# A change to a kernel

A Trainium2 kernel in raw Bass. Each change is traced through the code before it is run; then its result is given, and at the end why.

## The inputs

From the reference program:

~~~python
kernel_name = 'mk_gnn_resnorm_d1_gnn_r16_0762b3'
~~~

The reference program's inputs, by name, type and shape:

~~~text
x: float32 [512, 768]
src: int32 [16896]
dst: int32 [16896]
L0_gnn_W1: float32 [768, 6144]
L0_gnn_a_src1: float32 [8, 768]
L0_gnn_a_dst1: float32 [8, 768]
L0_gnn_b1: float32 [6144]
L0_gnn_W2: float32 [6144, 768]
L0_gnn_a_src2: float32 [1, 768]
L0_gnn_a_dst2: float32 [1, 768]
L0_gnn_b2: float32 [768]
~~~

## The kernel

This version passes the check below. Parts that the changes do not touch are left out, as marked.

~~~python
import concourse.bass as bass
from concourse import mybir
# ... lines 3 to 9 stand in the diff
    HALF = D // 2
    EJ = E // 128
    GROUPS = [27, 27, 26, 26, 26]
    STARTS = [sum(GROUPS[:g]) for g in range(len(GROUPS) + 1)]
    OHR = 11
    FIELD = 4096
# ... lines 16 to 36 stand in the diff
    def on_act(j):
# ... lines 38 to 41 left out
    with ctx:
        def sem(name):
            return ctx.enter_context(nc.semaphore(name))
        def sb(name, shape, dt, where=ctx):
            return where.enter_context(nc.sbuf_tensor(name, shape, dt))
# ... lines 47 to 58 stand in the diff
        idn = sb("idn", [128, 128], f32)
        oner = sb("oner", [128, 2], f32r)
        b1s = sb("b1s", [128, H * FT], f32)
# ... lines 62 to 68 left out
        with ExitStack() as c1:
            W1h = sb("W1h", [128, FT, D], f32r, c1)
            W1l = sb("W1l", [128, FT, D], f32r, c1)
        c2 = ctx.enter_context(ExitStack())
        xr = sb("xr", [128, NT, D], f32, c2)
        res = sb("res", [128, NT, D], f32, c2)
# ... lines 75 to 84 left out
        with ExitStack() as c3:
# ... lines 86 to 94 left out
            ioi = sb("ioi", [128, N], i32, c3)
            iof = sb("iof", [128, N], f16, c3)
# ... lines 97 to 104 stand in the diff
        y2 = sb("y2", [128, N], f32)
        gh = sb("gh", [128, FT, N], f32r)
        gl = sb("gl", [128, FT, N], f32r)
        ys = [L[:, 0, :], L[:, 1, :], y2[:, :]]
# ... lines 109 to 138 stand in the diff
            return (s_ohsa, ACT_J.index(j) + 1) if on_act(j) else (s_ohsd, DVE_J.index(j) + 1)
        def Pl_value(h, t):
            if h == 0:
                return (s_Pd, t // 2 + 1) if t % 2 else (s_Pl, t // 2 + 1)
            return s_Pl, 2 + 4 * (h - 1) + t + 1
# ... lines 144 to 152 stand in the diff
                return s_h32, 8 * h + n + 1
            if kind == "as":
                return s_amx, NT * h + NT
            if kind == "r2":
                return s_L, NT * (h + n) + NT
            if kind == "r1":
                return s_lk, NT * (h + n) + NT
            if kind == "den":
                return s_rb0, h + 1
            if kind == "A":
                return s_y, FT * h + n + 1
            return s_dn0, h + 1
# ... lines 165 to 184 stand in the diff
            def load_abc(h):
                if h > 1:
# ... lines 187 to 200 stand in the diff
                    load_raw("w2", h - 1, k)
# ... lines 202 to 220 left out
        def scalar_program(e):
# ... lines 222 to 232 left out
                e.activation(ohs[:, r, :], dist[:, z, :], ACT.Relu, bias=wf[:, j:j + 1], scale=nwf[:, j:j + 1]).then_inc(s_ohsa, 1)
# ... lines 234 to 278 stand in the diff
                            e.wait_ge(s_as02, h + 1)
                            for s, v in free:
# ... lines 281 to 290 left out
            def high_sum(h):
                s, v = sum_value(h)
                e.wait_ge(s, v)
                if h:
                    e.wait_ge(s_C, FT * (h - 1) + 1)
                e.copy(gh[:, 0, :], L[:, 0, :] if h else y2[:, :]).then_inc(s_smh, 1)
# ... lines 297 to 313 left out
            e.mul(nuf[:, :], uf[:, :], -1.0).then_inc(s_nu, 1)
            e.mul(nwf[:, :], wf[:, :], -1.0).then_inc(s_nu, 1)
            for j in range(OHR):
# ... lines 317 to 369 stand in the diff
                    high_w2(h - 1, 5)
                    scores(h, h, 0, NT, ring_bank("r2", h, 0), (gl_value(h - 1, FT - 1), (s_g, FT * h)), 3 * h + 2)
# ... lines 372 to 374 left out
                    high_sum(h)
                for c in range(FT):
# ... lines 377 to 385 stand in the diff
                high_g(h, FT - 1)
            high_w2(H - 1, 4)
# ... lines 388 to 418 left out
        def vector_program(e):
            def one_hot(j):
# ... lines 421 to 425 left out
                    e.wait_ge(s_hist, 2 * (j - OHR) + 2)
# ... lines 427 to 439 stand in the diff
                    if n and (h < H or t or not i):
                        e.wait_ge(s_asd, n if h < H else n - 1 if t else n)
                    e.tensor_tensor_reduce(
                        out=(junk2 if h == H and i else junk)[:, :], in0=get, in1=a_ap[:, i, :], op0=ALU.mult, op1=ALU.add,
                        scale=1.0, scalar=0.0, accum_out=asd[:, h % 2, i, t:t + 1]).then_inc(s_asd, 1)
# ... lines 445 to 453 stand in the diff
                n = 2 * h if h < H else 2 * H + lo
# ... lines 455 to 473 left out
            def scores(h, n, lo, hi, b1k, bc):
                d0, d1 = 128 * lo, 128 * hi
# ... lines 476 to 492 left out
            def low_P(n, t, d0, d1):
                e.wait_ge(s_Ph, NT * n + t + 1)
                e.tensor_tensor(Pl[:, t, d0:d1], L[:, t, d0:d1], Ph[:, t, d0:d1].bitcast(f32), ALU.subtract).then_inc(s_Pd, 1)
            def low_sum(h):
                e.wait_ge(s_smh, h + 1)
                e.tensor_tensor(gl[:, 0, :], L[:, 0, :] if h else y2[:, :], gh[:, 0, :].bitcast(f32), ALU.subtract).then_inc(s_sml, 1)
            def reciprocals(h, bank):
                e.wait_ge(s_den, h + 1)
                e.tensor_scalar(rb[:, :], bank[:, :], EPS, None, ALU.add).then_inc(s_rb0, 1)
                e.wait_ge(s_rb0, h + 1)
                e.reciprocal(rb[:, :], rb[:, :]).then_inc(s_rb, 1)
            def scale_A(h, c):
                m = FT * h + c
# ... lines 506 to 515 stand in the diff
                yt, et = ys[c % NY], exs[c % 2]
                e.wait_ge(s_ex, m + 1)
                e.tensor_scalar(et, et, 1.0, 1.0, ALU.min, ALU.subtract).then_inc(s_em, 1)
                e.wait_ge(s_em, m + 1)
                e.scalar_tensor_tensor(out=yt, in0=yt, scalar=b1s[:, m:m + 1], in1=et, op0=ALU.add, op1=ALU.max).then_inc(s_g, 1)
# ... lines 521 to 526 stand in the diff
            e.tensor_copy(df[:, :], di[:, :]).then_inc(s_key, 1)
            e.wait_ge(s_src, 16)
            e.tensor_scalar(up[:, :], si[:, :], 256.0, 1.0, ALU.is_ge, ALU.mult).then_inc(s_key, 1)
            e.wait_ge(s_key, 2)
            e.scalar_tensor_tensor(out=uf[:, :], in0=up[:, :], scalar=-256.0, in1=si[:, :], op0=ALU.mult, op1=ALU.add).then_inc(s_key, 1)
            e.tensor_scalar(wf[:, :], up[:, :], float(FIELD - 1), 1.0, ALU.mult, ALU.add).then_inc(s_key, 1)
# ... lines 533 to 562 stand in the diff
            low_sum(0)
            low_P(0, 1, 0, N)
# ... lines 565 to 607 stand in the diff
                e.tensor_tensor(xr[:, t, :], xr[:, t, :], b2b[:, :], ALU.add).then_inc(s_xb, 1)
# ... lines 609 to 629 left out
            for part, bank in ((0, O[3]), (1, ring_bank("r1", H, 1))):
                d0, d1 = 256 * part, 256 * part + 256
# ... lines 632 to 634 left out
            def tail_denom(part):
                lo = 2 * part
# ... lines 637 to 643 left out
            def residual(d, i):
                ob, lo, hi = D_pieces(d)[i]
# ... lines 646 to 653 left out
            def stats(d, i):
                lo, hi = D_pieces(d)[i][1:]
# ... lines 656 to 661 left out
            for d in range(NT):
# ... lines 663 to 676 left out
                if d < NT - 1:
                    e.scalar_tensor_tensor(
                        out=rs[:, d, 0:1], in0=mv[:, d, 0:1], scalar=-1.0, in1=rs[:, d, 1:2], op0=ALU.mult, op1=ALU.mult).then_inc(s_nm, 1)
                else:
# ... lines 681 to 695 stand in the diff
                e.tensor_tensor(W1l[:, k, :], Wr[:, n, :], W1h[:, k, :].bitcast(f32), ALU.subtract).then_inc(s_w1l, 1)
            def low_w2(h, k):
                n, _ = raw_slot("w2", h, k)
                m = FT * h + k
                e.wait_ge(s_w2h, m + 1)
                e.tensor_tensor(W2l[:, m % N2, :], Wr[:, n, :], W2h[:, m % N2, :].bitcast(f32), ALU.subtract).then_inc(s_w2l, 1)
# ... lines 702 to 710 stand in the diff
                        e.wait_ge(*low(a))
                        e.wait_ge(*low(b))
                    else:
                        e.wait_ge(s_sm, 3 * n + 2)
                    e.tensor_tensor(L[:, a, d0:d1], L[:, a, d0:d1], L[:, b, d0:d1], ALU.add).then_inc(s_sm, 1)
# ... lines 716 to 718 left out
            e.affine_select(
                out=idn[:, :], in_=idn[:, :], compare_op=ALU.not_equal, fill=1.0, base=0,
# ... lines 721 to 758 stand in the diff
                low_w2(H - 1, k)
            e.wait_ge(s_B, 8 * H)
            e.memset(epc[:, :], LN_EPS).then_inc(s_eps, 1)
            for t in range(NT):
                e.wait_ge(s_hh, NT * H + t + 1)
                e.tensor_tensor(hl[:, t, :], res[:, t, :], hh[:, t, :].bitcast(f32), ALU.subtract).then_inc(s_hl8, 1)
            for part in range(2):
# ... lines 766 to 777 stand in the diff
                    if between and f == 3:
                        between()
                    if t == 0 and c == 0:
                        e.wait_ge(s_w1h, FT * h + f + 1)
# ... lines 782 to 794 stand in the diff
                r = j % OHR
                if j == STARTS[g] and g > 1:
                    e.wait_ge(s_ji, 2 * (g - 2) + 2)
# ... lines 798 to 806 left out
            def sources(h, ready):
                bank = take("as", h, 0)
                e.wait_ge(s_asd, ready)
                broadcast(bank, asd[:, h % 2, 0, :], range(NT))
            def targets(h, lo, hi, banks, ready):
                e.wait_ge(s_r12, ready)
                for i, bank in zip((1, 0), banks):
# ... lines 814 to 831 stand in the diff
                        e.wait_ge(s_Ph, NT * h + t + 1)
                    e.matmul(bank[:, :], hh[:, t, cs], Ph[:, t, :], start=t == 0, stop=False)
                    if c == 0:
                        e.wait_ge(*Pl_value(h, t))
                    e.matmul(bank[:, :], hh[:, t, cs], Pl[:, t, :], start=False, stop=False)
                    if c == 0:
# ... lines 838 to 849 stand in the diff
                    elif p == 1:
                        e.wait_ge(s_w2l, m + 1)
                    else:
# ... lines 853 to 897 stand in the diff
                stage_C(H - 1, c)
# ... lines 899 to 905 left out
            def stage_D(d, t, i):
                ob, lo, hi = D_pieces(d)[i]
# ... lines 908 to 923 left out
                if t == NT - 1:
# ... lines 925 to 931 stand in the diff
# ... lines 932 to 972 left out
~~~

## The check

Each version is built for the chip and then run in the instruction-level simulator with its race detector on. The run must end, and the outputs must be finite and agree with the reference within bounds. A version can fail by a data race, a semaphore race, a deadlock, NaN or inf, wrong values, a read of memory that it has not written, or a refusal by the build. The simulator fills memory that was never written with NaN and refuses most reads of bytes that still belong to an earlier tile. The race detector takes semaphore waits and drains, with what follows from them, as order. Queue order serves between TensorE's matmuls and transposes, except in the row-tile case below; on another engine it does not order a compute instruction's write after an earlier compute instruction's read, whatever the distance. It also counts as data races, when nothing orders them, two engines on one PSUM bank and 32-partition quadrant, reads included; two matmuls from different row tiles of one tiling mode into one bank and quadrant; and two Pool instructions in which different Q7 cores both read or both write the same 16 partitions, the cores being counted from each operand's start partition. A wait on an engine's compute instruction covers its earlier compute instructions. Most reads of SBUF or PSUM bytes last written under another tensor's name are refused, padding included.

## Change 1, to the kernel above

~~~diff
--- before.py
+++ after.py
@@ -3,7 +3,7 @@
 from contextlib import ExitStack
 def gat_resnorm_kernel(nc, x, xT, src, dst, W1, as1, ad1, b1c, W2, as2, ad2, b2, out):
     f32, f32r, bf16 = mybir.dt.float32, mybir.dt.float32r, mybir.dt.bfloat16
-    i32, f16 = mybir.dt.int32, mybir.dt.float16
+    i32, u16, f16 = mybir.dt.int32, mybir.dt.uint16, mybir.dt.float16
     ALU, ACT = mybir.AluOpType, mybir.ActivationFunctionType
     N, D, H, E = 512, 768, 8, 16896
     NT, FT = N // 128, D // 128
@@ -16,21 +16,22 @@
     SLOPE, EPS, LN_EPS, BIG = 0.2, 1e-16, 1e-5, 1e30
     NR, N2, NY, LASTC = 5, 4, 3, 3
     EV, DE = 4, 12
-    B_AT = [54 + 6 * i for i in range(8)]
-    W_AT = [97 + 4 * i for i in range(6)]
-    LOADS = [key for k in range(FT) for key in (("x", 0, k), ("w1", 0, k))]
-    LOADS += [("w1", 1, k) for k in range(FT)] + [("w2", 0, k) for k in range(FT)] + [("w1", 2, k) for k in range(FT)]
-    for h in range(2, H):
+    EARLY = 3
+    X_AT = [11 + 7 * k for k in range(6)]
+    B_AT = [48 + 4 * i for i in range(8)] + [83 + 5 * i for i in range(8)]
+    LOADS = [("w1", 0, k) for k in range(FT - 1)]
+    LOADS += [("w1", h, k) for h in (1, 2) for k in range(FT)] + [("w2", 0, k) for k in range(FT)]
+    LOADS += [("w1", 3, k) for k in range(FT)] + [("w2", 1, k) for k in range(FT)]
+    for h in range(EARLY, H):
         LOADS += [("w2", h - 1, k) for k in range(FT)]
         LOADS += [("w1", h + 1, k) for k in range(FT) if h + 1 < H]
     LOADS += [("w2", H - 1, k) for k in range(FT)]
     LOAD_AT = {key: i for i, key in enumerate(LOADS)}
     def raw_slot(*key):
         return LOAD_AT[key] % NR, 16 * (LOAD_AT[key] // NR + 1)
-    RING = [("B", 0, n) for n in range(8)] + [("B", 1, 0), ("B", 1, 1), ("B", 1, 2), ("as", 0, 0), ("B", 1, 3)]
-    RING += [("r2", 0, 0), ("r1", 0, 0)] + [("A", 0, c) for c in range(FT)]
+    RING = [("B", h, n) for h in range(EARLY) for n in range(8)] + [("A", 0, 4), ("A", 0, 5)]
     for h in range(1, H):
-        RING += [("B", h, n) for n in range(8) if h > 1]
+        RING += [("B", h, n) for n in range(8) if h >= EARLY]
         RING += [("as", h, 0), ("r2", h, 0), ("r1", h, 0), ("den", h, 0)] + [("A", h, c) for c in range(FT)]
     RING += [("as", H, 0), ("r2", H, 1), ("r1", H, 1), ("tail", 0, 0), ("tail", 1, 0)]
     RING_AT = {use: i for i, use in enumerate(RING)}
@@ -47,12 +48,16 @@
         xTh = sb("xTh", [128, FT, N], f32r)
         xTl = sb("xTl", [128, FT, N], f32r)
         CT = sb("CT", [128, NT, N], f32)
+        with ExitStack() as c4:
+            Wx = sb("Wx", [128, D], f32, c4)
         Mk = sb("Mk", [128, NT, N], bf16)
         Wr = sb("Wr", [128, NR, D], f32)
         W2h = sb("W2h", [128, N2, D], f32r)
         W2l = sb("W2l", [128, N2, D], f32r)
         h32 = sb("h32", [128, 2, D], f32)
         hh = sb("hh", [128, NT, D], f32r)
+        with ExitStack() as c5:
+            xin = sb("xin", [128, FT, N], f32, c5)
         hl = sb("hl", [128, NT, D], f32r)
         abc = sb("abc", [128, 2, 2, D], f32)
         rb = sb("rb", [128, N], f32)
@@ -97,8 +102,6 @@
             ohd = sb("ohd", [128, OHR, N], bf16, c3)
             ohs = sb("ohs", [128, OHR, 256], bf16, c3)
             ji = sb("ji", [128, 2, 2, N], i32, c3)
-            jf = sb("jf", [128, 2, 2, N], i32, c3)
-            cnt = sb("cnt", [128, 2, 2, N], i32, c3)
         L = sb("L", [128, NT, N], f32)
         Ph = sb("Ph", [128, NT, N], f32r)
         Pl = sb("Pl", [128, NT, N], f32r)
@@ -109,30 +112,34 @@
         exs = [L[:, 2, :], L[:, 3, :]]
         O = [ctx.enter_context(nc.psum_tensor(f"O{i}", [128, 512], f32)) for i in range(6)]
         R = [ctx.enter_context(nc.psum_tensor(f"R{i}", [128, 512], f32)) for i in range(2)]
+        OWN = {("as", 0, 0): O[4], ("r2", 0, 0): O[0], ("r1", 0, 0): O[1], ("den", 0, 0): O[5],
+               ("A", 0, 0): O[2], ("A", 0, 1): O[3], ("A", 0, 2): O[0], ("A", 0, 3): O[1]}
         def ring_bank(*use):
-            return R[RING_AT[use] % 2]
+            return OWN[use] if use in OWN else R[RING_AT[use] % 2]
+        hs = nc.dram_tensor("h_rows", (2, NT, 128, D), f32, kind="Internal").ap()
         def Ocols(t):
             return [(O[t][:, 0:512], 0, 512), (O[4 + t // 2][:, 256 * (t % 2):256 * (t % 2) + 256], 512, 768)]
         def D_pieces(d):
             return [(O[d][:, 0:512], 0, 512), (O[4 + d % 2][:, 0:256], 512, 768)]
         PIECES = [[(0, *Ocols(0)[1]), (1, *Ocols(1)[1])], [(0, *Ocols(0)[0])], [(1, *Ocols(1)[0])],
                   [(2, *Ocols(2)[1]), (3, *Ocols(3)[1])], [(2, *Ocols(2)[0])], [(3, *Ocols(3)[0])]]
-        held = [h32[:, 0, :], h32[:, 1, :], res[:, 2, :], res[:, 3, :]]
         outv = out.rearrange("(t p) f -> p t f", p=128)
         s_src, s_dst, s_b1, s_out = sem("s_src"), sem("s_dst"), sem("s_b1"), sem("s_out")
         s_wr = [sem(f"s_wr{i}") for i in range(NR)]
+        s_xin, s_wx = [sem(f"s_xin{k}") for k in range(FT)], sem("s_wx")
+        s_sto, s_rel = [sem("s_sto0"), sem("s_sto1")], [sem("s_rel0"), sem("s_rel1")]
         s_abc = [sem(f"s_abc{i}") for i in range(4)]
         s_xr, s_b2, s_a2 = sem("s_xr"), sem("s_b2"), [sem("s_a20"), sem("s_a21")]
         s_io, s_cst, s_eps, s_iof, s_key, s_nu = (sem(n) for n in ("s_io", "s_cst", "s_eps", "s_iof", "s_key", "s_nu"))
         s_ohd, s_ohsd, s_ds, s_ohsa, s_hist = (sem(n) for n in ("s_ohd", "s_ohsd", "s_ds", "s_ohsa", "s_hist"))
-        s_ji, s_jf, s_cnt, s_CT, s_CTt, s_mk = (sem(n) for n in ("s_ji", "s_jf", "s_cnt", "s_CT", "s_CTt", "s_mk"))
+        s_ji, s_CT, s_CTt, s_mk = (sem(n) for n in ("s_ji", "s_CT", "s_CTt", "s_mk"))
         s_xh, s_xl, s_w1h, s_w1l, s_w2h, s_w2l = (sem(n) for n in ("s_xh", "s_xl", "s_w1h", "s_w1l", "s_w2h", "s_w2l"))
         s_B, s_h32, s_hh, s_hl, s_asd = (sem(n) for n in ("s_B", "s_h32", "s_hh", "s_hl", "s_asd"))
         s_as02, s_bc, s_amx, s_zm, s_mc, s_r12 = (sem(n) for n in ("s_as02", "s_bc", "s_amx", "s_zm", "s_mc", "s_r12"))
         s_L, s_lk, s_exp, s_P, s_Ph, s_Pl, s_Pd = (sem(n) for n in ("s_L", "s_lk", "s_exp", "s_P", "s_Ph", "s_Pl", "s_Pd"))
         s_sm, s_sd, s_smh, s_sml, s_den, s_rb0, s_rb = (sem(n) for n in ("s_sm", "s_sd", "s_smh", "s_sml", "s_den", "s_rb0", "s_rb"))
-        s_A, s_y, s_ex, s_em, s_g, s_gh, s_gl, s_gl0, s_C = (
-            sem(n) for n in ("s_A", "s_y", "s_ex", "s_em", "s_g", "s_gh", "s_gl", "s_gl0", "s_C"))
+        s_A, s_y, s_ex, s_em, s_g, s_gh, s_gl, s_C = (
+            sem(n) for n in ("s_A", "s_y", "s_ex", "s_em", "s_g", "s_gh", "s_gl", "s_C"))
         s_xb, s_hl8, s_prt, s_D, s_dn0, s_dn = (sem(n) for n in ("s_xb", "s_hl8", "s_prt", "s_D", "s_dn0", "s_dn"))
         s_res, s_st, s_mv, s_sq, s_rs, s_nm, s_fin = (sem(n) for n in ("s_res", "s_st", "s_mv", "s_sq", "s_rs", "s_nm", "s_fin"))
         def oh_value(j):
@@ -144,9 +151,11 @@
         def Pl_tail(part, t):
             return (s_Pd, 2 + 2 * part + t // 2 + 1) if t % 2 else (s_Pl, 30 + 2 * part + t // 2 + 1)
         def gl_value(h, c):
-            return (s_gl0, c + 1) if h == 0 else (s_gl, FT * (h - 1) + c + 1)
+            return s_gl, FT * h + c + 1
         def sum_value(h):
-            return (s_sd, 3 * h + 3) if h < 2 else (s_sm, 3 * (h - 1))
+            return (s_sm, 3 * h) if h else (s_sd, 3)
+        def w1_tile(h, k):
+            return (W2h[:, k, :], W2l[:, k, :]) if h == 1 and k < N2 else (W1h[:, k, :], W1l[:, k, :])
         def released(use):
             kind, h, n = use
             if kind == "B":
@@ -165,20 +174,15 @@
         def sync_program(e):
             e.dma_start(si[:, :], src.rearrange("(p j) -> p j", p=128)).then_inc(s_src, 16)
             e.dma_start(di[:, :], dst.rearrange("(p j) -> p j", p=128)).then_inc(s_dst, 16)
-            e.dma_start(b1s[:, :], b1c).then_inc(s_b1, 16)
             def load_raw(kind, h, k):
                 n = LOAD_AT[kind, h, k]
                 if n >= NR:
                     was, wh, wk = LOADS[n - NR]
-                    if was == "x":
-                        e.wait_ge(s_xl, wk + 1)
-                    elif was == "w1":
+                    if was == "w1":
                         e.wait_ge(s_w1l, FT * wh + wk + 1)
                     else:
                         e.wait_ge(s_w2l, FT * wh + wk + 1)
-                if kind == "x":
-                    e.dma_start(Wr[:, n % NR, 0:N], xT[128 * k:128 * k + 128, :]).then_inc(s_wr[n % NR], 16)
-                elif kind == "w1":
+                if kind == "w1":
                     e.dma_start(Wr[:, n % NR, :], W1[128 * k:128 * k + 128, D * h:D * h + D]).then_inc(s_wr[n % NR], 16)
                 else:
                     e.dma_start(Wr[:, n % NR, :], W2[D * h + 128 * k:D * h + 128 * k + 128, :]).then_inc(s_wr[n % NR], 16)
@@ -187,14 +191,56 @@
                     e.wait_ge(s_asd, 8 * (h - 2) + 8)
                 for i, a in enumerate((as1, ad1)):
                     e.dma_start(abc[:, h % 2, i, :], a[h:h + 1, :].broadcast_to([128, D])).then_inc(s_abc[2 * (h % 2) + i], 16)
+            def store_h(h, t):
+                e.wait_ge(s_h32, 8 * h + 2 * t + 2)
+                e.dma_start(hs[h - 1, t, :, :], h32[:, t % 2, :]).then_inc(s_sto[t % 2], 16)
+            def reload_h(h, t):
+                e.wait_ge(s_sto[t % 2], 64)
+                if h > 1 or t > 1:
+                    e.wait_ge(s_hl, NT * h + t - 1)
+                e.dma_start(h32[:, t % 2, :], hs[h - 1, t, :, :]).then_inc(s_rel[t % 2], 16)
+            for k in range(FT):
+                e.dma_start(xin[:, k, :], xT[128 * k:128 * k + 128, :]).then_inc(s_xin[k], 16)
+                if k < FT - 1:
+                    load_raw("w1", 0, k)
+                else:
+                    e.dma_start(Wx[:, :], W1[128 * k:128 * k + 128, 0:D]).then_inc(s_wx, 16)
             load_abc(0)
+            e.dma_start(b1s[:, :], b1c).then_inc(s_b1, 16)
             load_abc(1)
-            for key in LOADS[:22]:
-                load_raw(*key)
+            for h in (1, 2):
+                for k in range(FT):
+                    load_raw("w1", h, k)
+            store_h(1, 0)
+            for k in range(3):
+                load_raw("w2", 0, k)
+            for t in range(1, NT):
+                store_h(1, t)
             load_abc(2)
-            for key in LOADS[22:30]:
-                load_raw(*key)
-            for h in range(2, H):
+            load_raw("w2", 0, 3)
+            load_raw("w2", 0, 4)
+            store_h(2, 0)
+            load_raw("w2", 0, 5)
+            load_raw("w1", 3, 0)
+            store_h(2, 1)
+            load_raw("w1", 3, 1)
+            store_h(2, 2)
+            store_h(2, 3)
+            reload_h(1, 0)
+            reload_h(1, 1)
+            load_raw("w1", 3, 2)
+            reload_h(1, 2)
+            reload_h(1, 3)
+            for k in range(3, FT):
+                load_raw("w1", 3, k)
+            reload_h(2, 0)
+            reload_h(2, 1)
+            for k in range(FT):
+                load_raw("w2", 1, k)
+            load_abc(3)
+            reload_h(2, 2)
+            reload_h(2, 3)
+            for h in range(EARLY, H):
                 if h + 1 < H:
                     load_abc(h + 1)
                 for k in range(FT):
@@ -234,45 +280,60 @@
             def evict(g):
                 e.wait_ge(s_hist, 2 * STARTS[g + 1])
                 if g > 1:
-                    e.wait_ge(s_jf, 2 * (g - 1))
+                    e.wait_ge(s_CT, 2 * (g - 1))
                 for b in range(2):
-                    e.copy(ji[:, g % 2, b, :], O[2 * (g % 2) + b][:, :]).then_inc(s_ji, 1)
+                    e.mul(ji[:, g % 2, b, :], O[2 * (g % 2) + b][:, :], 65536.0 / FIELD).then_inc(s_ji, 1)
             def high_x(k):
-                n, v = raw_slot("x", 0, k)
-                e.wait_ge(s_wr[n], v)
-                e.copy(xTh[:, k, :], Wr[:, n, 0:N]).then_inc(s_xh, 1)
+                e.wait_ge(s_xin[k], 16)
+                e.copy(xTh[:, k, :], xin[:, k, :]).then_inc(s_xh, 1)
             def high_w1(h, k):
-                n, v = raw_slot("w1", h, k)
-                if h == 2 and k == 0:
-                    e.wait_ge(s_hl, NT + 4)
-                if h:
+                if h == 1 and k >= N2 or h == 2 and k < N2:
+                    e.wait_ge(s_B, 8)
+                elif h > 1:
                     e.wait_ge(s_B, 8 * h)
-                e.wait_ge(s_wr[n], v)
-                e.copy(W1h[:, k, :], Wr[:, n, :]).then_inc(s_w1h, 1)
+                if h == 0 and k == FT - 1:
+                    e.wait_ge(s_wx, 16)
+                    e.copy(w1_tile(h, k)[0], Wx[:, :]).then_inc(s_w1h, 1)
+                else:
+                    n, v = raw_slot("w1", h, k)
+                    e.wait_ge(s_wr[n], v)
+                    e.copy(w1_tile(h, k)[0], Wr[:, n, :]).then_inc(s_w1h, 1)
             def high_w2(h, k):
                 n, v = raw_slot("w2", h, k)
                 m = FT * h + k
                 if m >= N2:
                     e.wait_ge(s_C, m - N2 + 1)
+                else:
+                    e.wait_ge(s_B, 16)
                 e.wait_ge(s_wr[n], v)
                 e.copy(W2h[:, m % N2, :], Wr[:, n, :]).then_inc(s_w2h, 1)
             def evict_B(h, t, c):
-                m = NT * h + t
-                if m >= 2 and c == 0:
-                    e.wait_ge(s_hl, m - 1 if h != 2 or t > 1 else NT + t + 1)
+                if c == 0 and (h or t > 1):
+                    m = NT * h + t - 2
+                    if m < NT or h >= EARLY:
+                        e.wait_ge(s_hl, m + 1)
+                    else:
+                        e.wait_ge(s_sto[t % 2], 16 * ((m - NT) // 2 + 1))
+                        if m < 2 * NT:
+                            e.wait_ge(s_asd, 2 * m + 2)
                 e.wait_ge(s_B, 8 * h + 2 * t + c + 1)
                 e.copy(h32[:, t % 2, HALF * c:HALF * c + HALF], ring_bank("B", h, 2 * t + c)[:, 0:HALF]).then_inc(s_h32, 1)
-            def high_h(h, t, get, ready):
+            def high_h(h, t):
                 if h and t == 0:
                     e.wait_ge(s_A, FT * h)
-                e.wait_ge(s_h32, ready)
-                e.copy(hh[:, t, :], get).then_inc(s_hh, 1)
+                if 0 < h < EARLY:
+                    e.wait_ge(s_rel[t % 2], 32 * (h - 1) + 16 * (t // 2 + 1))
+                else:
+                    e.wait_ge(s_h32, 8 * h + 2 * t + 2)
+                e.copy(hh[:, t, :], h32[:, t % 2, :]).then_inc(s_hh, 1)
             def scaled_as(h, ready):
                 e.wait_ge(s_asd, ready)
                 e.mul(as02[:, :], asd[:, h % 2, 0, :], SLOPE).then_inc(s_as02, 1)
-            def scores(h, n, lo, hi, b2k, free, bc):
+            def scores(h, n, lo, hi, b2k, free, bc, between=None):
                 d0, d1 = 128 * lo, 128 * hi
                 for u in range(NT + 2):
+                    if between:
+                        between(u)
                     if u < NT:
                         if u == 0:
                             e.wait_ge(s_bc, bc)
@@ -317,53 +378,70 @@
                 if on_act(j):
                     one_hot(j)
             for j in range(EJ):
-                if j in B_AT:
-                    t, c = divmod(B_AT.index(j), 2)
-                    evict_B(0, t, c)
-                    if c:
-                        high_h(0, t, h32[:, t % 2, :], 2 * t + 2)
+                if j in X_AT:
+                    high_x(X_AT.index(j))
+                    high_w1(0, X_AT.index(j))
+                if j - 1 in B_AT:
+                    h, n = divmod(B_AT.index(j - 1), 8)
+                    evict_B(h, n // 2, n % 2)
+                    if h == 0 and n % 2:
+                        high_h(0, n // 2)
+                if j in B_AT[2:6]:
+                    high_w1(1, B_AT[2:6].index(j))
+                if j - 2 == B_AT[7]:
+                    high_w1(1, 4)
+                    high_w1(1, 5)
+                if j in B_AT[9:13]:
+                    high_w1(2, B_AT[9:13].index(j))
+                if j - 2 == B_AT[15]:
+                    high_w1(2, 4)
+                    high_w1(2, 5)
                 if j + OHR < EJ and on_act(j + OHR):
                     one_hot(j + OHR)
                 if j - EV in STARTS[1:5]:
                     evict(STARTS.index(j - EV) - 1)
-                if j % 4 == 1 and j // 4 < 2 * FT:
-                    if j % 8 == 1:
-                        high_x(j // 8)
+            evict(len(GROUPS) - 1)
+            high_w2(0, 0)
+            evict_B(2, 0, 0)
+            high_w2(0, 1)
+            evict_B(2, 0, 1)
+            high_w2(0, 2)
+            scaled_as(0, 8)
+            evict_B(2, 1, 0)
+            evict_B(2, 1, 1)
+            def head_2(u):
+                if u in (2, 4):
+                    evict_B(2, 2, u // 2 - 1)
+            scores(0, 0, 0, NT, ring_bank("r2", 0, 0), (), 2, head_2)
+            evict_B(2, 3, 0)
+            high_sum(0)
+            high_w2(0, 3)
+            evict_B(2, 3, 1)
+            for h in range(H):
+                if 0 < h < EARLY:
+                    high_h(h, 0)
+                    high_h(h, 1)
+                    if h == 1:
+                        high_w2(0, 4)
+                        high_w2(0, 5)
+                        high_w1(3, 0)
+                        high_w1(3, 1)
                     else:
-                        high_w1(0, j // 8)
-                if j in W_AT:
-                    high_w1(1, W_AT.index(j))
-            evict(len(GROUPS) - 1)
-            evict_B(1, 0, 0)
-            evict_B(1, 0, 1)
-            evict_B(1, 1, 0)
-            scaled_as(0, 8)
-            evict_B(1, 1, 1)
-            scores(0, 0, 0, NT, ring_bank("r2", 0, 0), (), 2)
-            high_sum(0)
-            for t in (2, 3):
-                for c in range(2):
-                    e.wait_ge(s_B, 16)
-                    e.copy(res[:, t, HALF * c:HALF * c + HALF], O[2 * t - 4 + c][:, 0:HALF]).then_inc(s_h32, 1)
-            for h in range(H):
-                if h == 1:
-                    for c in range(FT):
-                        if c == 0:
-                            scaled_as(1, 16)
-                        if c == 2:
-                            scores(1, 1, 0, NT, ring_bank("r2", 1, 0), (gl_value(0, FT - 1), (s_g, FT)), 5)
-                            for t in range(NT):
-                                high_h(1, t, held[t], 12 if t < 2 else 16)
-                            high_sum(1)
-                        if c + 4 < FT:
-                            high_w2(0, c + 4)
-                    for k in range(4):
-                        high_w1(2, k)
-                if h > 1:
+                        for k in range(2, FT):
+                            high_w2(1, k)
+                        high_h(2, 2)
+                        high_h(2, 3)
+                    scaled_as(h, 8 * h + 8)
+                    scores(h, h, 0, NT, ring_bank("r2", h, 0), (gl_value(h - 1, FT - 1), (s_g, FT * h)), 3 * h + 2)
+                    if h == 1:
+                        high_h(1, 2)
+                        high_h(1, 3)
+                    high_sum(h)
+                if h >= EARLY:
                     for t in range(NT):
                         for c in range(2):
                             evict_B(h, t, c)
-                        high_h(h, t, h32[:, t % 2, :], 8 * h + 2 * t + 2)
+                        high_h(h, t)
                         high_w2(h - 1, t)
                     scaled_as(h, 8 * h + 8)
                     high_w2(h - 1, 4)
@@ -377,9 +455,12 @@
                     exp_y(h, c)
                     if c:
                         high_g(h, c - 1)
-                    if h == 0 and c < N2:
-                        high_w2(0, c)
-                    if 0 < h < H - 1 and c < 2:
+                    if h == 1:
+                        if c < 4:
+                            high_w1(3, c + 2)
+                        else:
+                            high_w2(1, c - 4)
+                    if EARLY <= h < H - 1 and c < 2:
                         high_w1(h + 1, 4 + c)
                     if h == H - 1 and c < N2:
                         high_w2(h, c)
@@ -427,13 +508,24 @@
                 e.tensor_scalar(ohd[:, r, :], iof[:, :], df[:, j:j + 1], None, ALU.is_equal).then_inc(s_ohd, 1)
                 if not on_act(j):
                     e.tensor_scalar(ohs[:, r, :], iof[:, 0:256], uf[:, j:j + 1], wf[:, j:j + 1], ALU.is_equal, ALU.mult).then_inc(s_ohsd, 1)
-            def decode(g):
-                to = cnt if g == 0 else jf
+            def accumulate(g):
                 e.wait_ge(s_ji, 2 * g + 2)
-                if g > 1:
-                    e.wait_ge(s_cnt, g - 1)
-                e.tensor_scalar(to[:, 0, :, :], ji[:, g % 2, :, :], FIELD - 1, None, ALU.bitwise_and).then_inc(s_jf, 1)
-                e.tensor_scalar(to[:, 1, :, :], ji[:, g % 2, :, :], 12, None, ALU.logical_shift_right).then_inc(s_jf, 1)
+                for f in range(2):
+                    part, to = jp[:, g % 2, :, :, f], cv[:, f, :, :]
+                    if g == 0:
+                        e.tensor_scalar(to, part, 1.0 if f else FIELD / 65536.0, None, ALU.mult).then_inc(s_CT, 1)
+                    else:
+                        e.wait_ge(s_CT, 2 * g + f - 1)
+                        e.scalar_tensor_tensor(
+                            out=to, in0=part, scalar=1.0 if f else FIELD / 65536.0, in1=to, op0=ALU.mult, op1=ALU.add).then_inc(s_CT, 1)
+            def low_x(k):
+                e.wait_ge(s_xh, k + 1)
+                e.tensor_tensor(xTl[:, k, :], xin[:, k, :], xTh[:, k, :].bitcast(f32), ALU.subtract).then_inc(s_xl, 1)
+            def low_w1(h, k):
+                raw = Wx[:, :] if h == 0 and k == FT - 1 else Wr[:, raw_slot("w1", h, k)[0], :]
+                hi, lo = w1_tile(h, k)
+                e.wait_ge(s_w1h, FT * h + k + 1)
+                e.tensor_tensor(lo, raw, hi.bitcast(f32), ALU.subtract).then_inc(s_w1l, 1)
             def sums_h(h, t, get, a_ap):
                 for i in range(2):
                     n = 8 * h + 2 * t + i
@@ -445,9 +537,9 @@
             def wait_abc(h):
                 for i in range(2):
                     e.wait_ge(s_abc[2 * (h % 2) + i], 16 * (h // 2 + 1))
-            def low_h(h, t, get):
+            def low_h(h, t):
                 e.wait_ge(s_hh, NT * h + t + 1)
-                e.tensor_tensor(hl[:, t, :], get, hh[:, t, :].bitcast(f32), ALU.subtract).then_inc(s_hl, 1)
+                e.tensor_tensor(hl[:, t, :], h32[:, t % 2, :], hh[:, t, :].bitcast(f32), ALU.subtract).then_inc(s_hl, 1)
             def maxima(h, lo, hi, bank):
                 par = h % 2
                 ad = asd[:, par, 1, lo:hi]
@@ -506,10 +598,6 @@
                 e.wait_ge(s_A, m + 1)
                 if c == 0:
                     e.wait_ge(s_rb, h + 1)
-                if h == 0 and c >= NY:
-                    e.wait_ge(s_gl0, c - NY + 1)
-                if h == 1 and c < NY:
-                    e.wait_ge(s_gl0, FT)
                 e.tensor_tensor(ys[c % NY], ring_bank("A", h, c)[:, :], rb[:, :], ALU.mult).then_inc(s_y, 1)
             def elu(h, c):
                 m = FT * h + c
@@ -521,6 +609,8 @@
             def low_g(h, c):
                 e.wait_ge(s_gh, FT * h + c + 1)
                 e.tensor_tensor(gl[:, c, :], ys[c % NY], gh[:, c, :].bitcast(f32), ALU.subtract).then_inc(s_gl, 1)
+            cv = CT[:, :, :].rearrange("p (f b) n -> p f b n", f=2)
+            jp = ji[:, :, :, :].bitcast(u16).rearrange("p g b (n f) -> p g b n f", f=2)
             e.wait_ge(s_io, 1)
             e.tensor_copy(iof[:, :], ioi[:, :]).then_inc(s_iof, 1)
             e.wait_ge(s_dst, 16)
@@ -533,30 +623,36 @@
             for j in range(OHR):
                 one_hot(j)
             for j in range(EJ):
-                if j in B_AT[1::2]:
-                    t = B_AT.index(j) // 2
+                if j - 2 in X_AT:
+                    low_x(X_AT.index(j - 2))
+                    low_w1(0, X_AT.index(j - 2))
+                if j - 2 in B_AT[1::2]:
+                    h, t = divmod(B_AT[1::2].index(j - 2), NT)
                     if t == 0:
-                        wait_abc(0)
-                    e.wait_ge(s_h32, 2 * t + 2)
-                    sums_h(0, t, h32[:, t % 2, :], abc[:, 0, :, :])
-                    low_h(0, t, h32[:, t % 2, :])
+                        wait_abc(h)
+                    e.wait_ge(s_h32, 8 * h + 2 * t + 2)
+                    sums_h(h, t, h32[:, t % 2, :], abc[:, h, :, :])
+                    if h == 0:
+                        low_h(0, t)
+                if j - 1 in B_AT[2:6]:
+                    low_w1(1, B_AT[2:6].index(j - 1))
+                if j - 3 == B_AT[7]:
+                    low_w1(1, 4)
+                    low_w1(1, 5)
+                if j - 1 in B_AT[9:13]:
+                    low_w1(2, B_AT[9:13].index(j - 1))
+                if j - 3 == B_AT[15]:
+                    low_w1(2, 4)
+                    low_w1(2, 5)
                 if j + OHR < EJ:
                     one_hot(j + OHR)
                 if j - DE in STARTS[1:5]:
-                    decode(STARTS.index(j - DE) - 1)
-            decode(len(GROUPS) - 1)
-            cv = CT[:, :, :].rearrange("p (f b) n -> p f b n", f=2)
-            e.wait_ge(s_cnt, 3)
-            e.wait_ge(s_jf, 10)
-            for i in range(2):
-                e.tensor_tensor(cv[:, i, :, :], cnt[:, i, :, :], jf[:, i, :, :], ALU.add).then_inc(s_CT, 1)
+                    accumulate(STARTS.index(j - DE) - 1)
+            accumulate(len(GROUPS) - 1)
             for d in range(NT):
                 e.wait_ge(s_CTt, d + 1)
                 e.tensor_scalar(Mk[:, d, :], O[d][:, :], 0.0, -BIG, ALU.is_equal, ALU.mult).then_inc(s_mk, 1)
             maxima(0, 0, NT, ring_bank("as", 0, 0))
-            wait_abc(1)
-            e.wait_ge(s_h32, 10)
-            sums_h(1, 0, h32[:, 0, :], abc[:, 1, :, :])
             scores(0, 0, 0, NT, ring_bank("r1", 0, 0), 3)
             e.wait_ge(s_sd, 2)
             e.tensor_tensor(y2[:, :], y2[:, :], rb[:, :], ALU.add).then_inc(s_sd, 1)
@@ -565,43 +661,44 @@
             low_P(0, 3, 0, N)
             for h in range(H):
                 if h == 1:
-                    maxima(1, 0, NT, ring_bank("as", 1, 0))
-                    scores(1, 1, 0, NT, ring_bank("r1", 1, 0), 6)
-                    for n, (a, b) in enumerate(((0, 1), (2, 3), (0, 2))):
-                        e.wait_ge(*Pl_value(1, max(a, b)))
-                        if n == 2:
-                            e.wait_ge(s_sd, 5)
-                        e.tensor_tensor(L[:, a, :], L[:, a, :], L[:, b, :], ALU.add).then_inc(s_sd, 1)
-                    low_sum(1)
-                    for t in range(NT):
-                        low_h(1, t, held[t])
-                if h > 1:
+                    low_h(1, 0)
+                    low_h(1, 1)
+                if h == 2:
+                    low_h(2, 0)
+                    low_h(2, 1)
+                    for t in (2, 3):
+                        e.wait_ge(s_rel[t % 2], 64)
+                        sums_h(2, t, h32[:, t % 2, :], abc[:, 0, :, :])
+                        low_h(2, t)
+                if h >= EARLY:
                     for t in range(NT):
                         if t == 0:
                             wait_abc(h)
                         e.wait_ge(s_h32, 8 * h + 2 * t + 2)
                         sums_h(h, t, h32[:, t % 2, :], abc[:, h % 2, :, :])
-                        low_h(h, t, h32[:, t % 2, :])
+                        low_h(h, t)
+                if h:
                     maxima(h, 0, NT, ring_bank("as", h, 0))
                     scores(h, h, 0, NT, ring_bank("r1", h, 0), 3 * h + 3)
+                    if h == 1:
+                        low_h(1, 2)
+                        low_h(1, 3)
                     low_sum(h)
-                reciprocals(h, ring_bank("den", h, 0) if h else O[4])
+                    if h == 1:
+                        wait_abc(2)
+                        for t in range(2):
+                            e.wait_ge(s_rel[t], 48)
+                            sums_h(2, t, h32[:, t, :], abc[:, 0, :, :])
+                reciprocals(h, ring_bank("den", h, 0))
                 for c in range(FT):
                     scale_A(h, c)
-                    if h and c > 1:
+                    if c > 1:
                         low_g(h, c - 2)
                     if c:
                         elu(h, c - 1)
-                    if h == 0 and c == 1:
-                        e.wait_ge(s_h32, 12)
-                        sums_h(1, 1, h32[:, 1, :], abc[:, 1, :, :])
-                    if h == 0 and c in (2, 3):
-                        e.wait_ge(s_h32, 16)
-                        sums_h(1, c, res[:, c, :], abc[:, 1, :, :])
                 elu(h, FT - 1)
-                if h:
-                    low_g(h, FT - 2)
-                    low_g(h, FT - 1)
+                low_g(h, FT - 2)
+                low_g(h, FT - 1)
             e.wait_ge(s_xr, 16)
             e.wait_ge(s_b2, 16)
             for t in range(NT):
@@ -681,15 +778,6 @@
                     e.tensor_scalar(
                         res[:, d, :], res[:, d, :], mv[:, d, 0:1], rs[:, d, 1:2], ALU.subtract, ALU.mult).then_inc(s_fin, 1)
         def gpsimd_program(e):
-            def add_counts(g):
-                e.wait_ge(s_jf, 2 * g + 2)
-                if g > 1:
-                    e.wait_ge(s_cnt, g - 1)
-                e.tensor_tensor(cnt[:, :, :, :], cnt[:, :, :, :], jf[:, :, :, :], ALU.add).then_inc(s_cnt, 1)
-            def low_x(k):
-                n, _ = raw_slot("x", 0, k)
-                e.wait_ge(s_xh, k + 1)
-                e.tensor_tensor(xTl[:, k, :], Wr[:, n, 0:N], xTh[:, k, :].bitcast(f32), ALU.subtract).then_inc(s_xl, 1)
             def low_w1(h, k):
                 n, _ = raw_slot("w1", h, k)
                 e.wait_ge(s_w1h, FT * h + k + 1)
@@ -702,9 +790,6 @@
             def low_P(n, t, d0, d1):
                 e.wait_ge(s_Ph, NT * n + t + 1)
                 e.tensor_tensor(Pl[:, t, d0:d1], L[:, t, d0:d1], Ph[:, t, d0:d1].bitcast(f32), ALU.subtract).then_inc(s_Pl, 1)
-            def low_g0(c):
-                e.wait_ge(s_gh, c + 1)
-                e.tensor_tensor(gl[:, c, :], ys[c % NY], gh[:, c, :].bitcast(f32), ALU.subtract).then_inc(s_gl0, 1)
             def sums_P(n, d0, d1, low):
                 for i, (a, b) in enumerate(((0, 1), (2, 3), (0, 2))):
                     if i < 2:
@@ -721,38 +806,29 @@
                 pattern=[[-1, 128]], channel_multiplier=1).then_inc(s_cst, 1)
             e.wait_ge(s_cst, 2)
             e.tensor_scalar(oner[:, :], idn[:, 0:2], 0.0, 1.0, ALU.mult, ALU.add).then_inc(s_cst, 1)
-            for j in range(EJ):
-                if j - DE in STARTS[2:5]:
-                    add_counts(STARTS.index(j - DE) - 1)
-                if j % 4 == 1 and j // 4 < 2 * FT:
-                    if j % 8 == 1:
-                        low_x(j // 8)
-                    else:
-                        low_w1(0, j // 8)
-                if j in W_AT:
-                    low_w1(1, W_AT.index(j))
+            for k in range(3):
+                low_w2(0, k)
             low_P(0, 0, 0, N)
             low_P(0, 2, 0, N)
-            for c in range(FT):
-                if c > 1:
-                    low_g0(c - 2)
-                if c < N2:
-                    low_w2(0, c)
-            low_g0(FT - 2)
-            low_g0(FT - 1)
-            low_w2(0, 4)
-            low_w2(0, 5)
-            for t in range(NT):
-                low_P(1, t, 0, N)
-            for k in range(FT):
-                low_w1(2, k)
-            for h in range(2, H):
-                for k in range(FT):
-                    low_w2(h - 1, k)
+            low_w2(0, 3)
+            for h in range(1, H):
+                if h == 1:
+                    low_w2(0, 4)
+                    low_w2(0, 5)
+                    low_w1(3, 0)
+                    low_w1(3, 1)
+                elif h == 2:
+                    for k in range(2, FT):
+                        low_w1(3, k)
+                    for k in range(FT):
+                        low_w2(1, k)
+                else:
+                    for k in range(FT):
+                        low_w2(h - 1, k)
                 for t in range(NT):
                     low_P(h, t, 0, N)
-                sums_P(h - 2, 0, N, lambda t, h=h: Pl_value(h, t))
-                if h + 1 < H:
+                sums_P(h - 1, 0, N, lambda t, h=h: Pl_value(h, t))
+                if EARLY <= h < H - 1:
                     for k in range(FT):
                         low_w1(h + 1, k)
             for k in range(FT):
@@ -766,12 +842,13 @@
                 d0, d1 = 256 * part, 256 * part + 256
                 low_P(H + part, 0, d0, d1)
                 low_P(H + part, 2, d0, d1)
-                sums_P(6 + part, d0, d1, lambda t, part=part: Pl_tail(part, t))
+                sums_P(7 + part, d0, d1, lambda t, part=part: Pl_tail(part, t))
         def tensor_program(e):
             def take(*use):
-                n = RING_AT[use]
-                if n > 1:
-                    e.wait_ge(*released(RING[n - 2]))
+                if use not in OWN:
+                    n = RING_AT[use]
+                    if n > 1:
+                        e.wait_ge(*released(RING[n - 2]))
                 return ring_bank(*use)
             def half_B(h, t, c, bank, between=None):
                 for f in range(FT):
@@ -782,13 +859,14 @@
                         if h == 0:
                             e.wait_ge(s_xh, f + 1)
                     xs, ws = slice(128 * t, 128 * t + 128), slice(HALF * c, HALF * c + HALF)
-                    e.matmul(bank[:, 0:HALF], xTh[:, f, xs], W1h[:, f, ws], start=f == 0, stop=False)
+                    hi, lo = w1_tile(h, f)
+                    e.matmul(bank[:, 0:HALF], xTh[:, f, xs], hi[:, ws], start=f == 0, stop=False)
                     if t == 0 and c == 0:
                         e.wait_ge(s_w1l, FT * h + f + 1)
-                    e.matmul(bank[:, 0:HALF], xTh[:, f, xs], W1l[:, f, ws], start=False, stop=False)
+                    e.matmul(bank[:, 0:HALF], xTh[:, f, xs], lo[:, ws], start=False, stop=False)
                     if h == 0 and t == 0 and c == 0:
                         e.wait_ge(s_xl, f + 1)
-                    m = e.matmul(bank[:, 0:HALF], xTl[:, f, xs], W1h[:, f, ws], start=False, stop=f == FT - 1)
+                    m = e.matmul(bank[:, 0:HALF], xTl[:, f, xs], hi[:, ws], start=False, stop=f == FT - 1)
                 m.then_inc(s_B, 1)
             def count_block(j):
                 g = max(i for i in range(len(GROUPS)) if STARTS[i] <= j)
@@ -814,18 +892,15 @@
                     if bank is None:
                         bank = take(("r1", "r2")[i], h, 1 if h == H else 0)
                     broadcast(bank, r12[:, i, :], range(lo, hi))
-            def denominators(h, bank):
-                if h:
-                    bank = take("den", h, 0)
+            def denominators(h):
+                bank = take("den", h, 0)
                 e.wait_ge(s_smh, h + 1)
                 e.matmul(bank[:, :], oner[:, 0:1].broadcast_to([128, 128]), gh[:, 0, :], start=True, stop=False)
                 e.wait_ge(s_sml, h + 1)
                 e.matmul(bank[:, :], oner[:, 0:1].broadcast_to([128, 128]), gl[:, 0, :], start=False, stop=True).then_inc(s_den, 1)
-            def stage_A(h, c, between=None):
+            def stage_A(h, c):
                 bank = take("A", h, c)
                 for t in range(NT):
-                    if t == 0 and between:
-                        between()
                     cs = slice(128 * c, 128 * c + 128)
                     if c == 0:
                         e.wait_ge(s_hh, NT * h + t + 1)
@@ -838,12 +913,10 @@
                         e.wait_ge(s_hl, NT * h + t + 1)
                     m = e.matmul(bank[:, :], hl[:, t, cs], Ph[:, t, :], start=False, stop=t == NT - 1)
                 m.then_inc(s_A, 1)
-            def stage_C(h, c, groups=range(6), between=None):
+            def stage_C(h, c, groups=range(6)):
                 m = FT * h + c
                 q = m % N2
                 for p, (ga, wa) in enumerate(((gh, W2h), (gh, W2l), (gl, W2h))):
-                    if between and p == 1:
-                        between()
                     if p == 0:
                         e.wait_ge(s_w2h, m + 1)
                         e.wait_ge(s_gh, m + 1)
@@ -853,45 +926,47 @@
                         e.wait_ge(*gl_value(h, c))
                     first, last = h == 0 and c == 0 and p == 0, h == H - 1 and c == FT - 1 and p == 2
                     for n in groups:
+                        if first:
+                            e.wait_ge(*((s_amx, NT), (s_y, 3), (s_y, 4), (s_rb0, 1), (s_y, 1), (s_y, 2))[n])
                         for t, ob, lo, hi in PIECES[n]:
                             mm = e.matmul(ob, ga[:, c, 128 * t:128 * t + 128], wa[:, q, lo:hi],
                                           start=first and (hi - lo == 512 or t % 2 == 0), stop=last, skip_group_check=True)
                 mm.then_inc(s_C, 1)
             for j in range(EJ):
                 if j in B_AT:
-                    t, c = divmod(B_AT.index(j), 2)
-                    half_B(0, t, c, take("B", 0, 2 * t + c))
+                    h, n = divmod(B_AT.index(j), 8)
+                    half_B(h, n // 2, n % 2, take("B", h, n))
                 count_block(j)
-            for n in range(4):
-                if n == 3:
-                    e.wait_ge(s_CT, 2)
+            for n in range(8):
+                if n == 2:
+                    e.wait_ge(s_CT, 2 * len(GROUPS))
                     e.wait_ge(s_cst, 2)
-                    e.wait_ge(s_ji, 10)
+                    e.wait_ge(s_ji, 2 * len(GROUPS))
                     for d in range(NT):
                         for s in range(NT):
                             m = e.transpose(O[d][:, 128 * s:128 * s + 128], CT[:, s, 128 * d:128 * d + 128], idn[:, :])
                         m.then_inc(s_CTt, 1)
                     sources(0, 8)
-                half_B(1, n // 2, n % 2, take("B", 1, n))
-            for n in range(4):
-                e.wait_ge(s_mk, n + 1)
-                half_B(1, 2 + n // 2, n % 2, O[n], (lambda: targets(0, 0, NT, (None, None), 2)) if n == 0 else None)
-            stage_A(0, 0, lambda: denominators(0, O[4]))
-            for c in range(1, FT):
+                half_B(2, n // 2, n % 2, take("B", 2, n),
+                       (lambda: targets(0, 0, NT, (ring_bank("r2", 0, 0), ring_bank("r1", 0, 0)), 2)) if n == 4 else None)
+            for c in range(FT):
+                if c == 2:
+                    denominators(0)
+                    e.wait_ge(s_L, NT)
+                if c == 3:
+                    e.wait_ge(s_lk, NT)
                 stage_A(0, c)
-            e.wait_ge(s_h32, 16)
-            e.wait_ge(s_rb0, 1)
             for h in range(1, H):
-                if h > 1:
+                if h >= EARLY:
                     for n in range(8):
                         half_B(h, n // 2, n % 2, take("B", h, n))
                 for c in range(FT):
-                    stage_C(h - 1, c, between=(lambda: targets(1, 0, NT, (None, None), 4)) if h == 1 and c == 2 else None)
+                    stage_C(h - 1, c)
                     if c == 0:
                         sources(h, 8 * h + 8)
-                    if c == 1 and h > 1:
+                    if c == 1:
                         targets(h, 0, NT, (None, None), 2 * h + 2)
-                denominators(h, None)
+                denominators(h)
                 for c in range(FT):
                     stage_A(h, c)
             for c in range(LASTC):
@@ -925,7 +1000,7 @@
                     m.then_inc(s_D, 1)
             def tail_denominators(part):
                 bank = take("tail", part, 0)
-                e.wait_ge(s_sm, 3 * (6 + part) + 3)
+                e.wait_ge(s_sm, 3 * (7 + part) + 3)
                 for d in range(2 * part, 2 * part + 2):
                     m = e.matmul(bank[:, 2 * d:2 * d + 2], L[:, 0, 128 * d:128 * d + 128], oner[:, 0:2].bitcast(f32),
                                  start=d == 2 * part, stop=True, skip_group_check=True)
~~~

### Trace

1. Hunks in diff order.
 - Header and constants: `u16`, `EARLY = 3`, `X_AT`, a 16-entry `B_AT`, new `LOADS` and `RING`.
 - Buffers: `Wx` is scoped before `Mk` and `xin` before `hl`. `jf` and `cnt` go.
 - Banks and DRAM: `OWN` gives head 0 the banks O[0..5]. DRAM `hs` holds h rows of heads 1 and 2. `held` goes.
 - Semaphores: `s_xin`, `s_wx`, `s_sto`, `s_rel` are new; `s_jf`, `s_cnt`, `s_gl0` go. `gl_value` and `sum_value` are rewritten, and `w1_tile` is new.
 - Sync: a new load order with `store_h` and `reload_h`.
 - ScalarE: `evict`, `high_x`, `high_w1`, `high_w2`, `evict_B`, `high_h`, and a new order for heads 0 to 2.
 - VectorE: `accumulate`, `low_x`, `low_w1`, `low_g` for every head, and a new order.
 - GpSimd: loses the counting, `low_x` and `low_g0`; `sums_P` indices shift.
 - TensorE: `take`, `half_B`, `denominators`, `stage_C` and the order.

2. Aliased space. `Wx` takes 3072 bytes under `Mk` (4096). `xin` takes 12288 under `hl` (12288). Can `hl` be written while `xin` is still read by VectorE itself? `low_h(0,t)` waits `s_hh`, which follows `s_h32`, then `s_B`, and `half_B(0,0,0)` waits `s_xl` up to 6. That chain orders it. `Mk` follows `s_CTt`, and TensorE had waited `s_w1l` 6 by then.

3. Counting. `evict` stores 16 times the histogram, so a word is 16*c0 + 65536*c1. A group has at most 27*128 = 3456 edges: 16*3456 = 55296 fits the low 16 bits, and 3456*4096 stays below 2^24. The low half times 4096/65536 gives c0, and the high half gives c1. `e.wait_ge(s_CT, 2 * g + f - 1)` covers the same half's previous write: 2g-1 for f=0, 2g for f=1. `evict(2)` waits `s_CT` 2, which is both reads of group 0.

4. Raw ring, NR=5. w1(1,0) is load 5 (slot 0, behind `s_w1l` 1). w1(2,5) is load 16 behind w1(2,0), `s_w1l` 13. w2(0,0) is load 17 behind `s_w1l` 14. w2(1,5) is load 34 behind w2(1,0), `s_w2l` 7. The sync order matches `LOADS`. `s_w1l` passes from VectorE to GpSimd at 19, after `s_B` 24, which implies 18.

5. PSUM. A(0,2) goes to O[0] after `e.wait_ge(s_L, NT)`, A(0,3) to O[1] after `s_lk`. A(0,4) has ring index 24 and waits B(2,6), `s_h32` 23. The first `stage_C` waits `s_amx` 4 for O[4], `s_y` 3 and 4 for O[0] and O[1], `s_rb0` 1 for O[5], `s_y` 1 and 2 for O[2] and O[3]. Each matches that bank's last reader.

6. `h32` and `hs`. `evict_B(1,2,0)` has m=4 and waits `s_sto[0]` 16 and `s_asd` 10, which are store (1,0) and sums (1,0). `evict_B(2,1,0)` has m=7 and waits 32 and 16. `reload_h` waits 64, so all four stores of that parity have landed; the Trainium skill's DMA page says only the full count means landed. Each reload of one parity is separated from the last by an `s_hl` wait.

7. Does moving `low_g(0,·)` to VectorE leave `ys` open? `scale_A(0,3)` overwrites `ys[0]`, which `low_g(0,0)` reads earlier on the same engine. Between them `elu(0,1)` executes `e.wait_ge(s_em, m + 1)` for an instruction issued after `low_g(0,0)`, and that covers it.

8. Progress through head 1. ScalarE's `high_w2(0,5)` waits `s_C` 2. TensorE does `stage_C(0,0)`, then `sources(1, 16)`; `s_asd` 16 was reached inside the j loop. So `stage_C(0,1)` runs. `high_h(1,2)` follows the scores, its reload needs `s_hl` 5, and VectorE issued `low_h(1,0)` before `maxima`. `sums_P(0)` gives `s_sm` 3 for `sum_value(1)`. Head 1 drains; `sums_h(2,0)` and `sums_h(2,1)` bring `s_asd` to 20.

9. Progress into head 2, queue by queue.
 - ScalarE: `high_h(2,0)`, `high_h(2,1)`, then `for k in range(2, FT): high_w2(1, k)`, and only then `high_h(2, 2)`. With N2=4, `e.wait_ge(s_C, m - N2 + 1)` gives m=8: 5, m=9: 6, m=10: 7, m=11: 8.
 - TensorE: `stage_C(1,0)` brings `s_C` to 7. Then `if c == 0: sources(h, 8 * h + 8)` waits `s_asd` 24 before `stage_C(1,1)`, which is the eighth increment.
 - VectorE: `low_h(2,0)`, `low_h(2,1)`, then for t=2 `sums_h` (`s_asd` 22) and `low_h(2,2)`, which waits `s_hh` 4*2+2+1 = 11. Only after it comes t=3, which would bring 24.

10. Can `s_hh` 11 arrive otherwise? Its eleventh increment is `high_h(2,2)`, behind `high_w2(1,5)` on ScalarE. That waits `s_C` 8, behind the `s_asd` 24 wait on TensorE, behind `sums_h(2,3)` on VectorE, behind `low_h(2,2)`, which waits `s_hh` 11. Is another writer of `s_asd` available? Only `sums_h` increments it in the printed lines, and its own `e.wait_ge(s_asd, n ...)` fixes the order. Could TensorE reach `stage_C(1,1)` first? Its waits are in program order, so it cannot. The cycle is closed on every schedule.

11. Recheck of the numbers. `NR, N2, NY, LASTC = 5, 4, 3, 3` gives N2=4. Head 0's six `stage_C` calls give `s_C` 6, so `stage_C(1,1)` gives 8. Head 1 escaped the same shape because its sums were complete before `sources(1, 16)`. The counts stand.

12. Weighing. Space, aliasing, counting, ring, banks and DRAM round trip close on named waits. The head-2 cycle over ScalarE, TensorE and VectorE is certain and does not depend on timing. No earlier race was found in the printed lines. The forecast is a deadlock at head 2, with `s_C` at 7, `s_asd` at 22 and `s_hh` at 10.

Verdict before the run: it deadlocks (chance of passing: 4 in 100).

### Result

The version deadlocked.

~~~text
DeadlockException: Deadlock detected!
simulate(): machine quiescent with 19 timeline(s) still parked — deadlock:
  Core 0: ACT waits for PE, PE waits for DVE, DVE waits for ACT.
  Core 0: ACT is stuck at I-869 (EventSemaphore, just before kernel.py:309): s_C (Sem181) is 7 and must be >=
~~~

## Trying a fix

Steps 9 and 10 found it: the message's ACT, PE, DVE ring is theirs, with `s_C` at 7; the cut-off target is 8, from `high_w2(1, 5)`. Both `high_h` calls must precede that one conversion; conversions 2 to 4 need at most 7.

~~~diff
--- before.py
+++ after.py
@@ -428,8 +428,9 @@
                         high_w1(3, 1)
                     else:
-                        for k in range(2, FT):
+                        for k in range(2, FT - 1):
                             high_w2(1, k)
                         high_h(2, 2)
                         high_h(2, 3)
+                        high_w2(1, 5)
                     scaled_as(h, 8 * h + 8)
                     scores(h, h, 0, NT, ring_bank("r2", h, 0), (gl_value(h - 1, FT - 1), (s_g, FT * h)), 3 * h + 2)
~~~

`high_h(2, 2)` now follows waits of at most `s_C` 7, so `s_hh` 11 arrives, `s_asd` reaches 24, `stage_C(1, 1)` runs and `high_w2(1, 5)` gets its 8. GpSimd's `low_w2(1, 5)` still follows in order, and no count or buffer changes. The reloads need only `s_hl` 9 and 10. The risk is a race or a wrong value from head 2 onward that the deadlock hid; the ring and `evict_B(3, 0, 0)` counts hold. Chance of passing: 85 in 100.

The patched version passed the check.

The pass confirms that the cycle is gone; the patched version was not run on a chip. The patch cures the fault by order alone and gives up converting `high_w2(1, 5)` before the last two `high_h` calls. "Both `high_h` calls must precede" is too strong: `sums_h(2,3)` needs `low_h(2,2)`, not `high_h(2,3)`. "The reloads need only `s_hl` 9 and 10" omits `s_sto` 64 and, by the order of the sync queue, the `s_w2l` 7 that `load_raw("w2", 1, 5)` waits for ahead of them; neither needs `high_w2(1, 5)`.

## Why change 1 failed

Each engine's program meets its waits in order, so waits that form a circle never end. Before the change, head 2 used the general loop, whose four `high_h` calls all precede `high_w2(h - 1, 4)`; the last refill before the fourth of them asked `s_C` 5, and the one after it 6. A chip would hang too: the Trainium skill's page on debugging hangs lists unsatisfiable semaphore waits as a cause.

The trace in hindsight. Step 9 decided it by laying the three queues side by side, and step 10 closed the cycle; the run bears both out. Step 8's claim that head 1 drains leaned on score and maxima bodies partly left out; the stop in head 2 settles it. The deadlock itself says little on the banks, the aliasing and the DRAM round trip of steps 2 to 7; the patched version keeps those lines and passed the simulator.

To carry over. When a change reorders waits and work in an engine's queue, write the queues of the engines involved side by side with the running semaphore counts. Check that no wait needs an increment which, directly or through waits on other engines, needs work queued after that wait on its own engine; here the wait was a buffer refill's.
